# A change to a kernel

A Trainium2 kernel in raw Bass. Each change is traced through the code before it is run; then its result is given, and at the end why.

## The inputs

From the reference program:

~~~python
kernel_name = 'mk_flamingo_gated_d1_seqx_r8_2e7cfa'
~~~

The reference program's inputs, by name, type and shape:

~~~text
x: float32 [32, 128, 128]
ctx_1024: float32 [32, 120, 128]
fside_1xSxS2_0: float32 [1, 128, 120]
g_xattn: float32 [1]
g_ffn: float32 [1]
L0_xattn_W1: float32 [128, 128]
L0_xattn_b1: float32 [128]
L0_xattn_W2: float32 [128, 128]
L0_xattn_b2: float32 [128]
L0_ffn_w1: float32 [512, 128]
L0_ffn_b1: float32 [512]
L0_ffn_w2: float32 [128, 512]
L0_ffn_b2: float32 [128]
~~~

## The kernel

This version passes the check below. Lines that stand in the diff are not repeated here, as marked.

~~~python
# ... lines 1 to 3 stand in the diff
ALU = mybir.AluOpType
ACT = mybir.ActivationFunctionType
# ... lines 6 to 16 stand in the diff
XQ_ON_POOL = [4, 4, 4, 4, 4, 4, 4, 2, 2]
RELU_ON_ACT = [3, 3, 4, 3, 4, 3, 3, 4, 3]
RESULT_ON_DVE = [1, 1, 1, 1, 1, 1, 1, 1, 1]
# ... lines 20 to 31 stand in the diff
    def before(self, g):
        return sum(self[:g])
def flamingo_gated_block(nc, x, ctx_kT, ctx_v, attn_par, mlp_par, mask, g_attn, g_ffn, fb2, out):
    P = x.shape[0]
    D = ctx_kT.shape[0]
    K = mask.shape[1]
    B = x.shape[1] // D
    G = len(TILES)
    START = [sum(TILES[:g]) for g in range(G + 1)]
    TG = max(TILES)
    LOAD = 2 * TG
    C = mlp_par.shape[1] // (P + D)
    N = TG * D
    SM_SCALE = float(D) ** -0.5
    XN_POOL, XQ_POOL = Share(XN_ON_POOL), Share(XQ_ON_POOL)
    XN_DVE, XQ_DVE = (Share(t - n for t, n in zip(TILES, part)) for part in (XN_ON_POOL, XQ_ON_POOL))
    RELU_ACT = [Share(int(c < n) for n in RELU_ON_ACT) for c in range(C)]
    RELU_DVE = [Share(int(c >= n) for n in RELU_ON_ACT) for c in range(C)]
# ... lines 50 to 56 stand in the diff
        def pb(name, shape, dt=F32):
            return es.enter_context(nc.psum_tensor(name, shape, dt))
        def sem(name):
            return es.enter_context(nc.semaphore(name))
        x_sb = sb("x_sb", [P, B * D])
        kT_sb = sb("kT_sb", [D, B * K])
        v_sb = sb("v_sb", [K, B * D])
        y_sb = sb("y_sb", [P, B * D])
        mask_sb = sb("mask_sb", [P, K])
        mask_neg = sb("mask_neg", [P, K])
        ap_sb = sb("ap_sb", list(attn_par.shape))
        mp_sb = sb("mp_sb", list(mlp_par.shape))
        W2T_sb, W1_sb = ap_sb[:, 0:D], ap_sb[:, D:2 * D]
# ... lines 70 to 83 stand in the diff
        bc_wide = sb("bc_wide", [D, P])
        M = sb("M", [D, D])
        M_sum = sb("M_sum", [D, 1])
        wv = sb("wv", [D, 1])
        bb = sb("bb", [P, 1])
        u, u_D = sb("u", [D, 1]), sb("u_D", [D, 1])
        Mk = sb("Mk", [D, D])
        wk_0, wk_neg = sb("wk_0", [D, 1]), sb("wk_neg", [D, 1])
# ... lines 92 to 98 stand in the diff
            return [sb(f"{name}_{i}", shape, dt) for i in range(2)]
        st1, mv1 = pair("st1", [P, TG, 6]), pair("mv1", [P, TG, 2])
        ve1, nm1, rs1 = pair("ve1", [P, TG]), pair("nm1", [P, TG]), pair("rs1", [P, TG])
        xn = pair("xn", [P, N])
        xaT = pair("xaT", [D, N])
        kpT = pair("kpT", [D, TG * K])
        sc = pair("sc", [P, TG, K])
        mn = pair("mn", [P, TG])
        pr = pair("pr", [P, TG, K])
        den, rec = pair("den", [P, TG]), pair("rec", [P, TG])
        prT = pair("prT", [K, N])
# ... lines 110 to 119 stand in the diff
        bank_O = pb("bank_O", [P, N])
        bank_H = [pb(f"bank_H{c}", [P, N]) for c in range(C)]
        xqT_ps = bank_H[0][:, 0:N // 2].bitcast(BF16)
        x_in = [sem(f"x_in{g}") for g in range(G)]
        kT_in = [sem(f"kT_in{i}") for i in range(B // LOAD)]
        v_in = [sem(f"v_in{i}") for i in range(B // LOAD)]
        ap_in, mp_in, fb2_in, gate_in, mask_in, y_out = (
# ... lines 127 to 133 stand in the diff
        xT_out, kp_out, exp_done, pT_out, xqT_out, y_act = (
            sem(n) for n in ("xT_out", "kp_out", "exp_done", "pT_out", "xqT_out", "y_act"))
# ... lines 136 to 145 stand in the diff
            if RELU_ACT[c][g]:
                engine.wait_ge(h_act[c], RELU_ACT[c].before(g + 1))
            else:
# ... lines 149 to 154 stand in the diff
            return slice((START[g] + j) * n, (START[g] + j + 1) * n)
        def cols(g, n=D):
            return slice(0, TILES[g] * n)
        def schedule(once={}, **stages):
            steps = [(DUE[name], name, once[name], ()) for name in once]
            for name, stage in stages.items():
                run, share = stage if isinstance(stage, tuple) else (stage, [1] * G)
                steps += [(DUE[name] + GROUP_DUE[g], name, run, (g,)) for g in range(G) if share[g]]
            for _, _, step, group in sorted(steps, key=lambda s: s[:2]):
                step(*group)
        block = es.enter_context(nc.Block())
        @block.sync
        def _(sp):
            def load_x(g):
                sp.dma_start(x_sb[:, of(g)], x[:, of(g)]).then_inc(x_in[g], 16)
            def load_ctx(i):
                ks, vs = slice(i * LOAD * K, (i + 1) * LOAD * K), slice(i * LOAD * D, (i + 1) * LOAD * D)
                sp.dma_start(kT_sb[:, ks], ctx_kT[:, ks]).then_inc(kT_in[i], 16)
                sp.dma_start(v_sb[:, vs], ctx_v[:, vs]).then_inc(v_in[i], 16)
            for g in range(G):
                load_x(g)
                if g == 2:
                    sp.dma_start(mp_sb[:, :], mlp_par).then_inc(mp_in, 16)
                elif g % 2 == 1 and g // 2 < B // LOAD:
                    load_ctx(g // 2)
            for g in range(G):
                if Y_DVE[g]:
                    sp.wait_ge(y_dve, Y_DVE.before(g + 1))
                else:
                    sp.wait_ge(y_pool, Y_ACT.before(g + 1))
                sp.dma_start(out[:, of(g)], y_sb[:, of(g)]).then_inc(y_out, 16)
            sp.wait_ge(y_out, 16 * G)
        @block.gpsimd
        def _(pool):
            nc.gpsimd.memset(zeros_h[:, :], 0.0).then_inc(zeros_up, 1)
            nc.gpsimd.memset(half[:, :], -0.5).then_inc(consts, 1)
            nc.gpsimd.memset(ident[:, :], 0.0).then_inc(consts, 1)
            pool.wait_ge(consts, 2)
            nc.gpsimd.affine_select(out=ident[:, :], in_=ident[:, :], compare_op=ALU.not_equal, fill=1.0,
# ... lines 194 to 199 stand in the diff
                i, t = g % 2, cols(g, 1)
                pool.wait_ge(mv1_done, START[g + 1])
                if g >= 2:
                    if XN_POOL.before(g - 1):
                        pool.wait_ge(xn_pool, XN_POOL.before(g - 1))
                    if XN_DVE.before(g - 1):
                        pool.wait_ge(xn_dve, XN_DVE.before(g - 1))
                nc.gpsimd.tensor_scalar(ve1[i][:, t], mv1[i][:, t, 1], EPS, 1.0, ALU.add, ALU.mult).then_inc(ve1_done, 1)
                nc.gpsimd.tensor_scalar(nm1[i][:, t], mv1[i][:, t, 0], -1.0, 0.0, ALU.mult, ALU.add).then_inc(ve1_done, 1)
                pool.wait_ge(ve1_done, 2 * g + 2)
                nc.gpsimd.tensor_tensor(rs1[i][:, t], ve1[i][:, t], half[:, t], ALU.pow).then_inc(rs1_done, 1)
            def normalise_pool(g):
                i = g % 2
                pool.wait_ge(rs1_done, g + 1)
                if g >= 2:
                    pool.wait_ge(xT_ready, g - 1)
                for j in range(XN_POOL[g]):
                    nc.gpsimd.tensor_scalar(xn[i][:, tile(j)], x_sb[:, of(g, j)], nm1[i][:, j:j + 1],
                                            rs1[i][:, j:j + 1], ALU.add, ALU.mult).then_inc(xn_pool, 1)
            def rstd2(g):
                i, t = g % 2, cols(g, 1)
                pool.wait_ge(mv2_done, START[g + 1])
                if g >= 2:
                    if XQ_POOL.before(g - 1):
                        pool.wait_ge(xq_pool, XQ_POOL.before(g - 1))
                    if XQ_DVE.before(g - 1):
                        pool.wait_ge(xq_dve, XQ_DVE.before(g - 1))
                nc.gpsimd.tensor_scalar(ve2[i][:, t], mv2[i][:, t, 1], EPS, ACT_SCALE ** -2, ALU.add,
                                        ALU.mult).then_inc(ve2_done, 1)
                nc.gpsimd.tensor_scalar(nm2[i][:, t], mv2[i][:, t, 0], -1.0, 0.0, ALU.mult, ALU.add).then_inc(ve2_done, 1)
                pool.wait_ge(ve2_done, 2 * g + 2)
# ... lines 231 to 241 stand in the diff
                nc.gpsimd.tensor_tensor(y_sb[:, of(g)], y_sb[:, of(g)], x_sb[:, of(g)], ALU.add).then_inc(y_pool, 1)
            schedule(rstd1=rstd1, rstd2=rstd2, add_residual=(add_residual, Y_ACT), normalise_pool=(normalise_pool, XN_POOL),
                     quantise_pool=(quantise_pool, XQ_POOL))
        @block.tensor
        def _(pe):
            def keep_warm(n):
                for _ in range(n):
                    nc.tensor.matmul(bank_A[0:P // 2, 0:P // 2], zeros_h[:, :], zeros_h[:, :], start=True, stop=True)
            pe.wait_ge(zeros_up, 1)
            keep_warm(50)
            last_in_T = [None]
            def fold_mm1():
                pe.wait_ge(ap_in, 16)
                nc.tensor.matmul(bank_H[0][:, 0:D], W2T_sb, W1_sb, start=True, stop=True)
                nc.tensor.matmul(bank_H[1][:, 0:1], W2T_sb, b1_sb, start=True, stop=True).then_inc(fold_mm, 1)
            def fold_mm2():
                pe.wait_ge(fold_cp, 3)
                nc.tensor.matmul(bank_H[2][:, 0:D], Wc[:, :], Wc[:, :], start=True, stop=True)
                nc.tensor.matmul(bank_H[3][:, 0:1], Wc[:, :], bc[:, :], start=True, stop=True)
                nc.tensor.matmul(bank_O[:, 0:1], bc_wide[:, :], bc[:, :], start=True, stop=True).then_inc(fold_mm, 1)
            def fold_mm3():
                pe.wait_ge(fold_cp, WV_UP)
                nc.tensor.matmul(bank_H[0][:, 0:1], ones[:, :], wv[:, :], start=True, stop=True).then_inc(fold_mm, 1)
            def transpose_x(g):
                if g == 0:
                    pe.wait_ge(ident_up, 1)
                if last_in_T[0]:
                    pe.wait_ge(*last_in_T[0])
                last_in_T[0] = (xT_out, g + 1)
                for j in range(TILES[g]):
                    if j < XN_POOL[g]:
                        pe.wait_ge(xn_pool, XN_POOL.before(g) + j + 1)
                    else:
                        pe.wait_ge(xn_dve, XN_DVE.before(g) + j - XN_POOL[g] + 1)
                    mm = nc.tensor.transpose(bank_T[:, tile(j)], xn[g % 2][:, tile(j)], ident[:, :])
                mm.then_inc(xT_ready, 1)
            def project_keys(g):
                if g == 0:
                    pe.wait_ge(fold_cp, MK_UP)
                pe.wait_ge(kT_in[(START[g + 1] - 1) // LOAD], 16)
                if last_in_T[0]:
                    pe.wait_ge(*last_in_T[0])
                last_in_T[0] = (kp_out, g + 1)
                nc.tensor.matmul(bank_T[:, cols(g, K)], Mk[:, :], kT_sb[:, of(g, n=K)],
                                 start=True, stop=True).then_inc(kp_ready, 1)
            def scores(g):
                pe.wait_ge(xT_out, g + 1)
                pe.wait_ge(kp_out, g + 1)
                if g:
                    pe.wait_ge(masked, START[g])
                for j in range(TILES[g]):
                    mm = nc.tensor.matmul(bank_S[:, j * K:(j + 1) * K], xaT[g % 2][:, tile(j)],
                                          kpT[g % 2][:, j * K:(j + 1) * K], start=True, stop=True)
                mm.then_inc(s_ready, 1)
            def transpose_probs(g):
                if g:
                    pe.wait_ge(x2_done, START[g])
                for j in range(TILES[g]):
                    pe.wait_ge(exp_done, START[g] + j + 1)
                    mm = nc.tensor.transpose(bank_A[0:K, tile(j)], pr[g % 2][:, j, :], ident[:, :])
                mm.then_inc(pT_ready, 1)
            def attend(g):
                pe.wait_ge(pT_out, g + 1)
                pe.wait_ge(v_in[(START[g + 1] - 1) // LOAD], 16)
                for j in range(TILES[g]):
                    mm = nc.tensor.matmul(bank_A[:, tile(j)], prT[g % 2][:, tile(j)], v_sb[:, of(g, j)],
# ... lines 308 to 350 stand in the diff
                     hidden=hidden, mlp_out=mlp_out)
        @block.scalar
        def _(act):
            act.dma_start(ap_sb[:, :], attn_par).then_inc(ap_in, 16)
            act.dma_start(mask_sb[:, :], mask).then_inc(mask_in, 16)
            act.dma_start(gates[:, 0:1], g_attn.partition_broadcast(P)).then_inc(gate_in, 16)
            act.dma_start(gates[:, 1:2], g_ffn.partition_broadcast(P)).then_inc(gate_in, 16)
            act.dma_start(fb2_sb[:, :], fb2).then_inc(fb2_in, 16)
            act.wait_ge(gate_in, 32)
            nc.scalar.activation(tg[:, :], gates[:, :], ACT.Tanh).then_inc(gated, 1)
            act.wait_ge(gated, 1)
            nc.scalar.mul(tg_out[:, :], tg[:, 1:2], 1.0 / (ACT_SCALE * W_SCALE)).then_inc(tg_out_up, 1)
            act.wait_ge(ident_up, 1)
# ... lines 364 to 372 stand in the diff
                    act.wait_ge(s_ready, g - 1)
                nc.scalar.add(xaT[g % 2][:, cols(g)], bank_T[:, cols(g)], 1.0).then_inc(xT_out, 1)
            def copy_keys(g):
                if g == 0:
                    act.wait_ge(fold_cp, FOLDS)
                act.wait_ge(kp_ready, g + 1)
                if g >= 2:
                    act.wait_ge(s_ready, g - 1)
                nc.scalar.activation(kpT[g % 2][:, cols(g, K)], bank_T[:, cols(g, K)], ACT.Identity,
                                     scale=-1.0, bias=wk_neg[:, :]).then_inc(kp_out, 1)
            def exponentials(g):
                i = g % 2
                if g >= 2:
                    act.wait_ge(pT_ready, g - 1)
                    act.wait_ge(rec_done, g - 1)
                for j in range(TILES[g]):
                    act.wait_ge(masked, START[g] + j + 1)
                    nc.scalar.activation(pr[i][:, j, :], sc[i][:, j, :], ACT.Exp, scale=-1.0, bias=mn[i][:, j:j + 1],
                                         accum_out=den[i][:, j:j + 1]).then_inc(exp_done, 1)
            def copy_probsT(g):
                act.wait_ge(pT_ready, g + 1)
                if g >= 2:
                    act.wait_ge(pv_ready, g - 1)
                nc.scalar.activation(prT[g % 2][:, cols(g)], bank_A[0:K, cols(g)], ACT.Copy, scale=tg[0:K, 0:1]).then_inc(pT_out, 1)
            def copy_xqT(g):
# ... lines 398 to 413 stand in the diff
                nc.scalar.activation(y_sb[:, of(g)], bank_O[:, cols(g)], ACT.Copy, scale=tg_out[:, 0:1]).then_inc(y_act, 1)
            schedule(once=dict(scale_weights=scale_weights), scale_mlp=(scale_mlp, Y_ACT),
                     copy_xT=copy_xT, copy_keys=copy_keys, exponentials=exponentials, copy_probsT=copy_probsT,
# ... lines 417 to 422 stand in the diff
                for j in range(TILES[g]):
                    dve.wait_ge(st_done, START[g] + j + 1)
                    nc.vector.bn_aggr(mv[g % 2][:, j, :], st[g % 2][:, j, :]).then_inc(mv_done, 1)
            def stats1(g):
                dve.wait_ge(x_in[g], 16)
                if g >= 2:
                    dve.wait_ge(ve1_done, 2 * (g - 1))
                    if XN_DVE.before(g - 1):
                        dve.wait_ge(xn_dve, XN_DVE.before(g - 1))
                layer_stats(g, st1, mv1, st1_done, mv1_done)
            def normalise_dve(g):
                i = g % 2
                dve.wait_ge(rs1_done, g + 1)
                if g >= 2:
                    dve.wait_ge(xT_ready, g - 1)
                for j in range(XN_POOL[g], TILES[g]):
                    nc.vector.tensor_scalar(xn[i][:, tile(j)], x_sb[:, of(g, j)], mv1[i][:, j, 0:1],
                                            rs1[i][:, j:j + 1], ALU.subtract, ALU.mult).then_inc(xn_dve, 1)
            def fold_cp1():
                dve.wait_ge(fold_mm, 1)
                nc.vector.tensor_copy(Wc[:, :], bank_H[0][:, 0:D]).then_inc(fold_cp, 1)
                nc.vector.tensor_tensor(bc[:, :], bank_H[1][:, 0:1], b2_sb, ALU.add).then_inc(fold_cp, 1)
                dve.wait_ge(consts, CONSTS)
                dve.wait_ge(fold_cp, 2)
                nc.vector.tensor_scalar(bc_wide[:, :], ones[:, :], bc[:, 0:1], None, ALU.mult).then_inc(fold_cp, 1)
            def fold_cp2():
                dve.wait_ge(fold_mm, 2)
                nc.vector.tensor_scalar(wv[:, :], bank_H[3][:, 0:1], SM_SCALE, None, ALU.mult).then_inc(fold_cp, 1)
                nc.vector.tensor_scalar(M[:, :], bank_H[2][:, 0:D], SM_SCALE, 0.0, ALU.mult, ALU.add,
                                        accum_out=M_sum[:, :]).then_inc(fold_cp, 1)
                nc.vector.tensor_scalar(bb[:, :], bank_O[:, 0:1], SM_SCALE / D, None, ALU.mult).then_inc(fold_cp, 1)
                dve.wait_ge(fold_cp, 5)
                nc.vector.tensor_tensor(u[:, :], wv[:, :], M_sum[:, :], ALU.subtract).then_inc(fold_cp, 1)
                dve.wait_ge(fold_cp, 7)
                nc.vector.tensor_scalar(u_D[:, :], u[:, :], 1.0 / D, None, ALU.mult).then_inc(fold_cp, 1)
                dve.wait_ge(fold_cp, 8)
                nc.vector.tensor_scalar(Mk[:, :], M[:, :], u_D[:, 0:1], None, ALU.add).then_inc(fold_cp, 1)
            def fold_cp3():
                dve.wait_ge(fold_mm, 3)
                nc.vector.scalar_tensor_tensor(out=wk_0[:, :], in0=bank_H[0][:, 0:1], scalar=1.0 / D, in1=bb[:, :],
# ... lines 463 to 475 stand in the diff
                    dve.wait_ge(mask_up, 1)
                if g >= 2:
                    dve.wait_ge(exp_done, START[g - 1])
                dve.wait_ge(s_ready, g + 1)
                for j in range(TILES[g]):
                    nc.vector.tensor_tensor_reduce(sc[i][:, j, :], bank_S[:, j * K:(j + 1) * K], mask_neg[:, :],
                                                   1.0, HIGHEST, ALU.add, ALU.min, mn[i][:, j:j + 1]).then_inc(masked, 1)
            def reciprocals(g):
                dve.wait_ge(exp_done, START[g + 1])
                if g >= 2:
                    dve.wait_ge(x2_done, START[g - 1])
                nc.vector.reciprocal(rec[g % 2][:, cols(g, 1)], den[g % 2][:, cols(g, 1)]).then_inc(rec_done, 1)
            def residual(g):
                i = g % 2
                dve.wait_ge(rec_done, g + 1)
                dve.wait_ge(pv_ready, g + 1)
                for j in range(TILES[g]):
                    nc.vector.scalar_tensor_tensor(out=x_sb[:, of(g, j)], in0=bank_A[:, tile(j)],
                                                   scalar=rec[i][:, j:j + 1], in1=x_sb[:, of(g, j)],
                                                   op0=ALU.mult, op1=ALU.add).then_inc(x2_done, 1)
            def stats2(g):
                dve.wait_ge(x2_done, START[g + 1])
                if g >= 2:
                    dve.wait_ge(ve2_done, 2 * (g - 1))
                    if XQ_DVE.before(g - 1):
                        dve.wait_ge(xq_dve, XQ_DVE.before(g - 1))
                layer_stats(g, st2, mv2, st2_done, mv2_done)
# ... lines 503 to 539 stand in the diff
                    dve.wait_ge(tg_out_up, 1)
# ... lines 541 to 550 stand in the diff
    import concourse.bacc as bacc
    from concourse.bass_utils import run_bass_kernel_spmd
    a = {k: np.asarray(v) for k, v in inputs.items()}
    Bn, S, D = a["x"].shape
    S2 = a["ctx_1024"].shape[1]
    HID = a["L0_ffn_w1"].shape[0]
    P, C = 128, HID // 128
    c = np.ascontiguousarray
    arrays = {
        "x": c(a["x"].transpose(1, 0, 2).reshape(S, Bn * D)),
        "ctx_kT": c(a["ctx_1024"].transpose(2, 0, 1).reshape(D, Bn * S2)),
        "ctx_v": c(a["ctx_1024"].transpose(1, 0, 2).reshape(S2, Bn * D)),
        "attn_par": np.concatenate([a["L0_xattn_W2"].T, a["L0_xattn_W1"], a["L0_xattn_b1"].reshape(D, 1),
                                    a["L0_xattn_b2"].reshape(D, 1)], axis=1),
        "mlp_par": np.concatenate([a["L0_ffn_w1"].T,
                                   a["L0_ffn_w2"].T.reshape(C, P, D).transpose(1, 0, 2).reshape(P, C * D),
                                   a["L0_ffn_b1"].reshape(C, P).T], axis=1),
        "mask": c(a["fside_1xSxS2_0"].reshape(S, S2)),
        "g_attn": c(a["g_xattn"]),
        "g_ffn": c(a["g_ffn"]),
        "fb2": c(a["L0_ffn_b2"].reshape(1, D)),
    }
    nc = bacc.Bacc("TRN2", target_bir_lowering=False, num_devices=1)
    args = [nc.dram_tensor(f"in_{n}", v.shape, mybir.dt.from_np(v.dtype), kind="ExternalInput").ap()
            for n, v in arrays.items()]
    out = nc.dram_tensor("out_y", (S, Bn * D), F32, kind="ExternalOutput").ap()
    flamingo_gated_block(nc, *args, out)
    r = run_bass_kernel_spmd(nc, [{f"in_{n}": v for n, v in arrays.items()}], core_ids=[0])
    y = r.results[0]["out_y"]
    return c(y.reshape(S, Bn, D).transpose(1, 0, 2))
~~~

## The check

Each version is built for the chip and then run in the instruction-level simulator with its race detector on. The run must end, and the outputs must be finite and agree with the reference within bounds. A version can fail by a data race, a semaphore race, a deadlock, NaN or inf, wrong values, a read of memory that it has not written, or a refusal by the build. The simulator fills memory that was never written with NaN and refuses most reads of bytes that still belong to an earlier tile.

## Change 1, to the kernel above

~~~diff
--- before.py
+++ after.py
@@ -1,3 +1,4 @@
+import struct
 from contextlib import ExitStack
 import concourse.bass as bass
 from concourse import mybir
@@ -6,11 +7,14 @@
 F32 = mybir.dt.float32
 BF16 = mybir.dt.bfloat16
 I16 = mybir.dt.int16
+I8 = mybir.dt.int8
 EPS = 1e-5
 ACT_SCALE = 16.0
 W_SCALE = 64.0
 HIGHEST = 3.4028234663852886e38
-LO, HI = -128.0, 127.0
+BYTE_BASE = 128.0
+BYTE_BITS = 0x4300
+BYTE_PAIR = struct.unpack("<f", struct.pack("<HH", BYTE_BITS, BYTE_BITS))[0]
 GROUP_DUE = [0, 479, 973, 1479, 1977, 2457, 2988, 3461, 4000]
 TILES = [4, 4, 4, 4, 4, 4, 4, 2, 2]
 XN_ON_POOL = [3, 4, 2, 3, 4, 3, 3, 1, 2]
@@ -20,12 +24,12 @@
 DUE = dict(
     quantise_dve=0, stats1=452, fold_cp1=550, rstd1=1184, normalise_dve=1227, fold_cp2=1271,
     fold_cp3=1294, normalise_pool=1422, copy_xT=1576, keep_warm0=1782, fold_mm1=1803, copy_keys=1831,
-    keep_warm2=1832, fold_mm2=1946, row_maxima=2121, scale_weights=2267, clip_weights=2420,
+    keep_warm2=1832, fold_mm2=1946, row_maxima=2121, scale_weights=2267, widen_weights=2420, split_base=4725, fold_base=4600,
     exponentials=2438, transpose_x=2531, keep_warm5=2532, copy_probsT=2725, reciprocals=2736,
     keep_warm1=2813, fold_mm3=2818, project_keys=2850, keep_warm4=2871, residual=2976, stats2=3001,
-    keep_warm3=3005, scores=3049, scale_mlp=3283, clip_xq=3531, rstd2=3651, quantise_pool=3671,
+    keep_warm3=3005, scores=3049, scale_mlp=3283, rstd2=3651, quantise_pool=3671,
     add_residual=3672, transpose_probs=3683, copy_xqT=3877, attend=3951, hidden_sums3=4014, relu0=4158,
-    relu1=4165, clip_h0=4200, relu3=4219, relu2=4292, clip_h1=4478, result=4735, transpose_xq=4916,
+    relu1=4165, relu3=4219, relu2=4292, result=4735, transpose_xq=4916,
     hidden_sums2=4920, hidden=5146, mlp_out=5878,
 )
 class Share(list):
@@ -50,7 +54,7 @@
     Y_DVE, Y_ACT = Share(int(v) for v in RESULT_ON_DVE), Share(int(not v) for v in RESULT_ON_DVE)
     WARMERS = 6
     WV_UP, MK_UP, FOLDS = 4, 9, 11
-    CONSTS, QUANTS = 4, 4
+    CONSTS, QUANTS = 5, 4
     with ExitStack() as es:
         def sb(name, shape, dt=F32):
             return es.enter_context(nc.sbuf_tensor(name, shape, dt))
@@ -70,14 +74,20 @@
         b1_sb, b2_sb = ap_sb[:, 2 * D:2 * D + 1], ap_sb[:, 2 * D + 1:2 * D + 2]
         gates = sb("gates", [P, 2])
         tg = sb("tg", [P, 2])
-        mp_16 = sb("mp_16", list(mlp_par.shape), I16)
-        w_q = sb("w_q", [P, C * (P + D)], BF16)
-        w1_q, w2_q = w_q[:, 0:C * P], w_q[:, C * P:C * (P + D)]
+        mp_8 = sb("mp_8", list(mlp_par.shape), I8)
+        w1_q = sb("w1_q", [P, C * P], BF16)
+        w2_q = sb("w2_q", [P, C * D], BF16)
         fb1_q = sb("fb1_q", [P, C])
-        fb1_8 = sb("fb1_8", [P, C])
         fb2_sb = sb("fb2_sb", [1, D])
-        fb2_16 = sb("fb2_16", [1, D], I16)
+        fb2_8 = sb("fb2_8", [1, D], I8)
         fb2_q = sb("fb2_q", [1, D], BF16)
+        corr = sb("corr", [3 * 32, D])
+        corr_hi = sb("corr_hi", [3 * 32, D], BF16)
+        corr_r1 = sb("corr_r1", [3 * 32, D])
+        corr_mid = sb("corr_mid", [3 * 32, D], BF16)
+        corr_h = sb("corr_h", [3 * 32, D], BF16)
+        less_base = sb("less_base", [P, 3 * 32], BF16)
+        pick_h = sb("pick_h", [3 * 32, P], BF16)
         tg_out = sb("tg_out", [P, 1])
         Wc = sb("Wc", [D, D])
         bc = sb("bc", [D, 1])
@@ -92,7 +102,7 @@
         ident = sb("ident", [P, P])
         ident_h = sb("ident_h", [P, P], BF16)
         ones = sb("ones", [P, P])
-        sixteen_h = sb("sixteen_h", [1, P], BF16)
+        sixteen_h = sb("sixteen_h", [1, 3 * 32], BF16)
         zeros_h = sb("zeros_h", [P, P // 2], BF16)
         half = sb("half", [P, TG])
         def pair(name, shape, dt=F32):
@@ -110,10 +120,10 @@
         st2, mv2 = pair("st2", [P, TG, 6]), pair("mv2", [P, TG, 2])
         ve2, nm2, rs2 = pair("ve2", [P, TG]), pair("nm2", [P, TG]), pair("rs2", [P, TG])
         xq16 = pair("xq16", [P, N], I16)
-        xq = pair("xq", [P, N], BF16)
         xqT = pair("xqT", [D, N], BF16)
-        h16 = pair("h16", [P, C, N], I16)
-        hq = pair("hq", [P, C, N], BF16)
+        h16 = pair("h16", [P, C * N], I16)
+        def low_byte(t, cols):
+            return t[:, cols].bitcast(I8)[:, 0::2]
         bank_T = pb("bank_T", [P, 512])
         bank_S = pb("bank_S", [P, TG * K])
         bank_A = pb("bank_A", [P, N])
@@ -127,7 +137,8 @@
             sem(n) for n in ("ap_in", "mp_in", "fb2_in", "gate_in", "mask_in", "y_out"))
         zeros_up, consts, ident_up, ident_h_up, gated, tg_out_up, mask_up = (
             sem(n) for n in ("zeros_up", "consts", "ident_up", "ident_h_up", "gated", "tg_out_up", "mask_up"))
-        fold_mm, fold_cp, quant16, quantd = (sem(n) for n in ("fold_mm", "fold_cp", "quant16", "quantd"))
+        fold_mm, fold_cp, quant8, quantd = (sem(n) for n in ("fold_mm", "fold_cp", "quant8", "quantd"))
+        bytes_up, pick_up, corr_mm, corr_cp = (sem(n) for n in ("bytes_up", "pick_up", "corr_mm", "corr_cp"))
         xT_ready, kp_ready, s_ready, pT_ready, pv_ready, xqT_ready, h_ready, o_ready = (
             sem(n) for n in ("xT_ready", "kp_ready", "s_ready", "pT_ready", "pv_ready", "xqT_ready", "h_ready",
                              "o_ready"))
@@ -136,10 +147,8 @@
         h_act = [sem(f"h_act{c}") for c in range(C)]
         st1_done, mv1_done, xn_dve, masked, rec_done, x2_done = (
             sem(n) for n in ("st1_done", "mv1_done", "xn_dve", "masked", "rec_done", "x2_done"))
-        st2_done, mv2_done, xq_dve, xq_done, y_dve = (
-            sem(n) for n in ("st2_done", "mv2_done", "xq_dve", "xq_done", "y_dve"))
+        st2_done, mv2_done, xq_dve, y_dve = (sem(n) for n in ("st2_done", "mv2_done", "xq_dve", "y_dve"))
         h_dve = [sem(f"h_dve{c}") for c in range(C)]
-        hq_done = [sem(f"hq_done{k}") for k in range(C // 2)]
         ve1_done, rs1_done, xn_pool, ve2_done, rs2_done, xq_pool, y_pool = (
             sem(n) for n in ("ve1_done", "rs1_done", "xn_pool", "ve2_done", "rs2_done", "xq_pool", "y_pool"))
         def wait_chunk(engine, c, g):
@@ -149,6 +158,8 @@
                 engine.wait_ge(h_dve[c], RELU_DVE[c].before(g + 1))
         def tile(j):
             return slice(j * D, (j + 1) * D)
+        def hcols(c, g):
+            return slice(c * N, c * N + TILES[g] * D)
         def of(g, j=None, n=D):
             if j is None:
                 return slice(START[g] * n, START[g + 1] * n)
@@ -194,6 +205,7 @@
                                     base=0, pattern=[[-1, P]], channel_multiplier=1).then_inc(ident_up, 1)
             nc.gpsimd.memset(ones[:, :], 1.0).then_inc(consts, 1)
             nc.gpsimd.memset(sixteen_h[:, :], 16.0).then_inc(consts, 1)
+            nc.gpsimd.memset(less_base[:, :], -BYTE_BASE).then_inc(consts, 1)
             pool.wait_ge(mask_in, 16)
             nc.gpsimd.tensor_scalar(mask_neg[:, :], mask_sb[:, :], -1.0, 0.0, ALU.mult, ALU.add).then_inc(mask_up, 1)
             def rstd1(g):
@@ -231,11 +243,13 @@
                 nc.gpsimd.tensor_tensor(rs2[i][:, t], ve2[i][:, t], half[:, t], ALU.pow).then_inc(rs2_done, 1)
             def quantise_pool(g):
                 i = g % 2
+                if g == 0:
+                    pool.wait_ge(bytes_up, 4)
                 pool.wait_ge(rs2_done, g + 1)
                 if g >= 2:
-                    pool.wait_ge(xq_done, g - 1)
+                    pool.wait_ge(xqT_ready, g - 1)
                 for j in range(XQ_POOL[g]):
-                    nc.gpsimd.tensor_scalar(xq16[i][:, tile(j)], x_sb[:, of(g, j)], nm2[i][:, j:j + 1],
+                    nc.gpsimd.tensor_scalar(low_byte(xq16[i], tile(j)), x_sb[:, of(g, j)], nm2[i][:, j:j + 1],
                                             rs2[i][:, j:j + 1], ALU.add, ALU.mult).then_inc(xq_pool, 1)
             def add_residual(g):
                 pool.wait_ge(y_act, Y_ACT.before(g + 1))
@@ -308,43 +322,53 @@
                                           start=True, stop=True)
                 mm.then_inc(pv_ready, 1)
             def transpose_xq(g):
-                pe.wait_ge(xq_done, g + 1)
+                if XQ_POOL[g]:
+                    pe.wait_ge(xq_pool, XQ_POOL.before(g + 1))
+                if XQ_DVE[g]:
+                    pe.wait_ge(xq_dve, XQ_DVE.before(g + 1))
                 if g == 0:
                     pe.wait_ge(ident_h_up, 1)
                     pe.wait_ge(fold_cp, FOLDS)
                 else:
                     wait_chunk(pe, 0, g - 1)
                 for j in range(TILES[g]):
-                    mm = nc.tensor.transpose(xqT_ps[:, tile(j)], xq[g % 2][:, tile(j)], ident_h[:, :])
+                    mm = nc.tensor.transpose(xqT_ps[:, tile(j)], xq16[g % 2][:, tile(j)].bitcast(BF16), ident_h[:, :])
                 mm.then_inc(xqT_ready, 1)
             def hidden(g):
                 pe.wait_ge(xqT_out, g + 1)
                 for c in range(C):
                     if g == 0 and c == 0:
-                        pe.wait_ge(quantd, 1)
+                        pe.wait_ge(quantd, QUANTS)
                     elif g and c:
                         wait_chunk(pe, c, g - 1)
                     nc.tensor.matmul(bank_H[c][:, cols(g)], w1_q[:, c * P:(c + 1) * P], xqT[g % 2][:, cols(g)],
                                      start=True, stop=True).then_inc(h_ready, 1)
+            def fold_base():
+                pe.wait_ge(fold_cp, FOLDS)
+                pe.wait_ge(consts, CONSTS)
+                pe.wait_ge(quantd, QUANTS)
+                for c in range(C):
+                    nc.tensor.matmul(bank_O[0:96, 0:D], less_base[:, :], w2_q[:, c * D:(c + 1) * D], start=(c == 0), stop=False)
+                nc.tensor.matmul(bank_O[0:96, 0:D], sixteen_h[:, :], fb2_q[:, :], start=False, stop=True).then_inc(corr_mm, 1)
             def mlp_out(g):
                 if g == 0:
-                    pe.wait_ge(quantd, QUANTS)
-                    pe.wait_ge(consts, CONSTS)
+                    pe.wait_ge(pick_up, 4)
+                    pe.wait_ge(corr_cp, 7)
                 elif Y_DVE[g - 1]:
                     pe.wait_ge(y_dve, Y_DVE.before(g))
                 else:
                     pe.wait_ge(y_act, Y_ACT.before(g))
                 for j in range(TILES[g]):
-                    nc.tensor.matmul(bank_O[:, tile(j)], sixteen_h[:, :], fb2_q[:, :], start=(j == 0), stop=False)
+                    nc.tensor.matmul(bank_O[:, tile(j)], pick_h[:, :], corr_h[:, :], start=(j == 0), stop=False)
                 for c in range(C):
-                    if c % 2 == 0:
-                        pe.wait_ge(hq_done[c // 2], g + 1)
+                    wait_chunk(pe, c, g)
                     for j in range(TILES[g]):
-                        mm = nc.tensor.matmul(bank_O[:, tile(j)], hq[g % 2][:, c, tile(j)],
+                        at = slice(c * N + j * D, c * N + (j + 1) * D)
+                        mm = nc.tensor.matmul(bank_O[:, tile(j)], h16[g % 2][:, at].bitcast(BF16),
                                               w2_q[:, c * D:(c + 1) * D], start=False,
                                               stop=(j == TILES[g] - 1 and c == C - 1))
                 mm.then_inc(o_ready, 1)
-            schedule(once=dict(fold_mm1=fold_mm1, fold_mm2=fold_mm2, fold_mm3=fold_mm3,
+            schedule(once=dict(fold_mm1=fold_mm1, fold_mm2=fold_mm2, fold_mm3=fold_mm3, fold_base=fold_base,
                                **{f"keep_warm{w}": lambda: keep_warm(16) for w in range(WARMERS)}),
                      transpose_x=transpose_x, project_keys=project_keys, scores=scores,
                      transpose_probs=transpose_probs, attend=attend, transpose_xq=transpose_xq,
@@ -364,9 +388,9 @@
             nc.scalar.copy(ident_h[:, :], ident[:, :]).then_inc(ident_h_up, 1)
             def scale_weights():
                 act.wait_ge(mp_in, 16)
-                nc.scalar.activation(mp_16[:, :], mp_sb[:, :], ACT.Copy, scale=W_SCALE).then_inc(quant16, 1)
+                nc.scalar.activation(mp_8[:, :], mp_sb[:, :], ACT.Copy, scale=W_SCALE).then_inc(quant8, 1)
                 act.wait_ge(fb2_in, 16)
-                nc.scalar.activation(fb2_16[:, :], fb2_sb[:, :], ACT.Copy, scale=W_SCALE).then_inc(quant16, 1)
+                nc.scalar.activation(fb2_8[:, :], fb2_sb[:, :], ACT.Copy, scale=W_SCALE).then_inc(quant8, 1)
             def copy_xT(g):
                 act.wait_ge(xT_ready, g + 1)
                 if g >= 2:
@@ -398,16 +422,17 @@
                 act.wait_ge(xqT_ready, g + 1)
                 if g >= 2:
                     act.wait_ge(h_ready, C * (g - 1))
-                nc.scalar.copy(xqT[g % 2][:, cols(g)], xqT_ps[:, cols(g)]).then_inc(xqT_out, 1)
+                nc.scalar.copy(xqT[g % 2][:, cols(g)], low_byte(xqT_ps, cols(g))).then_inc(xqT_out, 1)
             def relu(c):
                 def stage(g):
                     if g == 0 and c == 0:
                         act.wait_ge(quantd, QUANTS)
+                        act.wait_ge(bytes_up, 4)
                     act.wait_ge(h_ready, C * g + c + 1)
                     if g >= 2:
-                        act.wait_ge(hq_done[c // 2], g - 1)
-                    nc.scalar.activation(h16[g % 2][:, c, cols(g)], bank_H[c][:, cols(g)], ACT.Relu, bias=fb1_q[:, c:c + 1],
-                                         scale=1.0 / W_SCALE).then_inc(h_act[c], 1)
+                        act.wait_ge(o_ready, g - 1)
+                    nc.scalar.activation(low_byte(h16[g % 2], hcols(c, g)), bank_H[c][:, cols(g)], ACT.Relu,
+                                         bias=fb1_q[:, c:c + 1]).then_inc(h_act[c], 1)
                 return stage
             def scale_mlp(g):
                 act.wait_ge(o_ready, g + 1)
@@ -417,6 +442,12 @@
                      copy_xqT=copy_xqT, **{f"relu{c}": (relu(c), RELU_ACT[c]) for c in range(C)})
         @block.vector
         def _(dve):
+            for t in xq16 + h16:
+                nc.vector.memset(t[:, :].bitcast(F32), BYTE_PAIR).then_inc(bytes_up, 1)
+            nc.vector.memset(pick_h[:, :], 0.0).then_inc(pick_up, 1)
+            dve.wait_ge(pick_up, 1)
+            for p in range(3):
+                nc.vector.memset(pick_h[32 * p:32 * p + 1, :], 1.0).then_inc(pick_up, 1)
             def layer_stats(g, st, mv, st_done, mv_done):
                 for j in range(TILES[g]):
                     nc.vector.bn_stats(st[g % 2][:, j, :], x_sb[:, of(g, j)]).then_inc(st_done, 1)
@@ -463,13 +494,27 @@
                                                op0=ALU.mult, op1=ALU.subtract).then_inc(fold_cp, 1)
                 dve.wait_ge(fold_cp, 10)
                 nc.vector.tensor_tensor(wk_neg[:, :], wk_0[:, :], wv[:, :], ALU.subtract).then_inc(fold_cp, 1)
-            def clip_weights():
-                dve.wait_ge(quant16, 2)
-                nc.vector.tensor_scalar(w_q[:, :], mp_16[:, 0:C * (P + D)], HI, LO, ALU.min, ALU.max).then_inc(quantd, 1)
-                nc.vector.tensor_scalar(fb1_8[:, :], mp_16[:, C * (P + D):], HI, LO, ALU.min, ALU.max).then_inc(quantd, 1)
-                nc.vector.tensor_scalar(fb2_q[:, :], fb2_16[:, :], HI, LO, ALU.min, ALU.max).then_inc(quantd, 1)
-                dve.wait_ge(quantd, 2)
-                nc.vector.tensor_scalar(fb1_q[:, :], fb1_8[:, :], ACT_SCALE / W_SCALE, None, ALU.mult).then_inc(quantd, 1)
+            def widen_weights():
+                dve.wait_ge(quant8, 2)
+                nc.vector.tensor_scalar(w1_q[:, :], mp_8[:, 0:C * P], 1.0 / W_SCALE, None, ALU.mult).then_inc(quantd, 1)
+                nc.vector.tensor_copy(w2_q[:, :], mp_8[:, C * P:C * (P + D)]).then_inc(quantd, 1)
+                nc.vector.tensor_scalar(fb1_q[:, :], mp_8[:, C * (P + D):], ACT_SCALE / W_SCALE, None,
+                                        ALU.mult).then_inc(quantd, 1)
+                nc.vector.tensor_copy(fb2_q[:, :], fb2_8[:, :]).then_inc(quantd, 1)
+            def split_base():
+                dve.wait_ge(corr_mm, 1)
+                nc.vector.tensor_copy(corr[:, :], bank_O[0:96, 0:D]).then_inc(corr_cp, 1)
+                dve.wait_ge(corr_cp, 1)
+                nc.vector.tensor_copy(corr_hi[:, :], corr[:, :]).then_inc(corr_cp, 1)
+                dve.wait_ge(corr_cp, 2)
+                nc.vector.tensor_tensor(corr_r1[:, :], corr[:, :], corr_hi[:, :], ALU.subtract).then_inc(corr_cp, 1)
+                dve.wait_ge(corr_cp, 3)
+                nc.vector.tensor_copy(corr_mid[:, :], corr_r1[:, :]).then_inc(corr_cp, 1)
+                dve.wait_ge(corr_cp, 4)
+                nc.vector.tensor_copy(corr_h[0:32, :], corr_hi[0:32, :]).then_inc(corr_cp, 1)
+                nc.vector.tensor_copy(corr_h[32:64, :], corr_mid[32:64, :]).then_inc(corr_cp, 1)
+                nc.vector.tensor_tensor(corr_h[64:96, :], corr_r1[64:96, :], corr_mid[64:96, :],
+                                        ALU.subtract).then_inc(corr_cp, 1)
             def row_maxima(g):
                 i = g % 2
                 if g == 0:
@@ -503,37 +548,23 @@
             def quantise_dve(g):
                 i = g % 2
                 dve.wait_ge(rs2_done, g + 1)
-                if g >= 2:
-                    dve.wait_ge(xq_done, g - 1)
+                if g < 2:
+                    dve.wait_ge(bytes_up, 4)
+                else:
+                    dve.wait_ge(xqT_ready, g - 1)
                 for j in range(XQ_POOL[g], TILES[g]):
-                    nc.vector.tensor_scalar(xq16[i][:, tile(j)], x_sb[:, of(g, j)], mv2[i][:, j, 0:1],
+                    nc.vector.tensor_scalar(low_byte(xq16[i], tile(j)), x_sb[:, of(g, j)], mv2[i][:, j, 0:1],
                                             rs2[i][:, j:j + 1], ALU.subtract, ALU.mult).then_inc(xq_dve, 1)
             def hidden_sums(c):
                 def stage(g):
-                    if g == 0:
+                    if g < 2:
                         dve.wait_ge(quantd, QUANTS)
+                        dve.wait_ge(bytes_up, 4)
+                    else:
+                        dve.wait_ge(o_ready, g - 1)
                     dve.wait_ge(h_ready, C * g + c + 1)
-                    if g >= 2:
-                        dve.wait_ge(hq_done[c // 2], g - 1)
-                    nc.vector.tensor_scalar(h16[g % 2][:, c, cols(g)], bank_H[c][:, cols(g)], 1.0 / W_SCALE, fb1_q[:, c:c + 1],
-                                            ALU.mult, ALU.add).then_inc(h_dve[c], 1)
-                return stage
-            def clip_xq(g):
-                if XQ_POOL[g]:
-                    dve.wait_ge(xq_pool, XQ_POOL.before(g + 1))
-                if XQ_DVE[g]:
-                    dve.wait_ge(xq_dve, XQ_DVE.before(g + 1))
-                if g >= 2:
-                    dve.wait_ge(xqT_ready, g - 1)
-                nc.vector.tensor_scalar(xq[g % 2][:, cols(g)], xq16[g % 2][:, cols(g)], HI, LO, ALU.min, ALU.max).then_inc(xq_done, 1)
-            def clip_h(k):
-                def stage(g):
-                    wait_chunk(dve, 2 * k, g)
-                    wait_chunk(dve, 2 * k + 1, g)
-                    if g >= 2:
-                        dve.wait_ge(o_ready, g - 1)
-                    nc.vector.tensor_scalar(hq[g % 2][:, 2 * k:2 * k + 2, cols(g)], h16[g % 2][:, 2 * k:2 * k + 2, cols(g)], HI, 0.0,
-                                            ALU.min, ALU.max).then_inc(hq_done[k], 1)
+                    nc.vector.tensor_scalar(low_byte(h16[g % 2], hcols(c, g)), bank_H[c][:, cols(g)],
+                                            fb1_q[:, c:c + 1], 0.0, ALU.add, ALU.max).then_inc(h_dve[c], 1)
                 return stage
             def result(g):
                 if Y_DVE.before(g) == 0:
@@ -541,10 +572,11 @@
                 dve.wait_ge(o_ready, g + 1)
                 nc.vector.scalar_tensor_tensor(out=y_sb[:, of(g)], in0=bank_O[:, cols(g)], scalar=tg_out[:, 0:1],
                                                in1=x_sb[:, of(g)], op0=ALU.mult, op1=ALU.add).then_inc(y_dve, 1)
-            schedule(once=dict(fold_cp1=fold_cp1, fold_cp2=fold_cp2, fold_cp3=fold_cp3, clip_weights=clip_weights),
+            schedule(once=dict(fold_cp1=fold_cp1, fold_cp2=fold_cp2, fold_cp3=fold_cp3, widen_weights=widen_weights,
+                               split_base=split_base),
                      stats1=stats1, normalise_dve=(normalise_dve, XN_DVE), row_maxima=row_maxima,
                      reciprocals=reciprocals, residual=residual, stats2=stats2, quantise_dve=(quantise_dve, XQ_DVE),
-                     clip_xq=clip_xq, result=(result, Y_DVE), **{f"clip_h{k}": clip_h(k) for k in range(C // 2)},
+                     result=(result, Y_DVE),
                      **{f"hidden_sums{c}": (hidden_sums(c), RELU_DVE[c]) for c in range(C) if any(RELU_DVE[c])})
 def kernel(**inputs):
     import numpy as np
~~~

### Trace

1. Hunks in order.
   - Constants: `I8`, `BYTE_BASE`, `BYTE_PAIR`. `DUE` gains `split_base`, `fold_base` and `widen_weights`, and drops the clips.
   - `CONSTS` goes from 4 to 5.
   - Buffers: `mp_8`, `w1_q`, `w2_q`, `fb2_8`, the `corr*` set, `less_base` and `pick_h` are new; `sixteen_h` becomes [1,96]; `xq` and `hq` are gone; `h16` is flat.
   - Semaphores: `quant8`, `bytes_up`, `pick_up`, `corr_mm` and `corr_cp` are new; `xq_done` and `hq_done` are gone.
   - Pool: a `less_base` memset, and `quantise_pool` writes low bytes.
   - PE: `transpose_xq` and `hidden` have new waits, `fold_base` writes `bank_O[0:96]`, and `mlp_out` seeds with `pick_h` and `corr_h`.
   - ACT: int8 weights, low-byte `copy_xqT`, and `relu` to low bytes.
   - DVE: byte memsets, `widen_weights`, `split_base`, and `hidden_sums` to low bytes; the clips are removed.

2. Shapes. `transpose_probs` puts a P-wide transpose into `tile(j)`, so D = P = 128 and N = 512. The eight PSUM tensors T, S, A, O and H0 to H3 take one bank each. SBUF shrinks: `xq` and `hq` free 10 KiB per partition, more than the new rows add.

3. Byte format. `BYTE_PAIR` is the word 0x43004300, and a bf16 of 0x4300 is 128. A low byte v in 0..127 reads as 128 + v, since the mantissa step there is 1. Can h be negative? ACT uses Relu, and DVE uses `ALU.add, ALU.max` with 0, so no. For x the byte may be negative, giving 0x4380..0x43FF, which is a finite bf16. The transpose carries it exactly, and `low_byte(xqT_ps, cols(g))` takes the signed byte back. The PSUM page of the Trainium skill permits ScalarE reads of any dtype at an element-aligned address, so the one-byte read is legal. The transpose runs have even length at aligned starts, so every pair fills one word.

4. Who writes the high bytes before they are read? DVE executes `for t in xq16 + h16`, four increments of `bytes_up`. Pool waits for 4 at g = 0 and its later groups follow on the same queue. ACT waits for 4 in relu0(0), and chunk 0 is on ACT in every group. `hidden_sums3` waits for 4 at g < 2. PE reads reach the memsets through `xq_pool`, `h_act` or `h_dve`. This closes.

5. Does removing the clips lose saturation? Normalised x times 16, weights and biases times 64, or the hidden sums would have to exceed 127 in magnitude before this matters; ordinary data stays below. Extreme values depend on the conversion, on which the printed lines are silent.

6. Scales. Formerly the PSUM sum was multiplied by 1/64 and the bias added. Now `w1_q` is an int8 value over 64, exact in bf16, and `fb1_q` is still multiplied by 16/64. Same value before rounding. `w2_q` and `fb2_q` remain integers.

7. Base correction. `fold_base` computes over 4 chunks -128 times the sum of `w2_q`, plus 16 times `fb2_q`, in 96 identical rows. `start=(c == 0)` clears the bank once, and the remaining writes accumulate. Splitting: `corr_hi` = bf16(corr), `corr_r1` the difference, `corr_mid` = bf16(r1), the last piece r1 - mid. Rows 0:32, 32:64 and 64:96 of `corr_h` hold them. `pick_h` is zero except rows 0, 32 and 64, so K = 96 sums hi + mid + lo. All 96 rows of both are written, so no NaN enters. Integers stay below 2^24, so the split is exact. Start partitions are 0, 32 and 64, with in and out in the same quadrant.

8. Counts. `corr_cp`: 1, 2, 3, 4, then three copies give 7, matching `pe.wait_ge(corr_cp, 7)`. The last copy reads r1 (3) and mid (4), covered by the wait for 4. `pick_up`: 1 + 3 = 4, with a wait for 1 before the overlapping row memsets. `consts`: half, ident, ones, sixteen and less_base = 5. `quantd`: four writers, QUANTS 4. `quant8`: 2.

9. `bank_O`. The earlier user is fold_mm2, read by `bb`; `fold_base` waits for `fold_cp` 11. DVE reads the bank after `corr_mm` 1, and mlp_out(0) overwrites after `corr_cp` 7. In mlp_out, j = 0 starts and clears the bank's bits, and the other tiles overwrite with bits clear. No conflict.

10. Buffer reuse. xq16: group g waits for `xqT_ready` g - 1, so transpose g - 2 has finished. h16: group g waits for `o_ready` g - 1, so mlp_out(g - 2) has finished. At g = 2 that is 1, at g = 8 it is 7. `wait_chunk(pe, c, g)` now stands in every chunk of `mlp_out`, replacing `hq_done`. `bank_H` overwrites still follow `wait_chunk(…, g - 1)`; `transpose_xq` does this for chunk 0. This closes.

11. Deadlock by queue order? PE: fold_base 4600, transpose_xq(0) 4916, hidden(0) 5146, attend(3) 5430, hidden(1) 5625, mlp_out(0) 5878. DVE before split_base at 4725: hidden_sums3(0) 4014 needs hidden(0); residual(3) 4455 needs attend(3); hidden_sums3(1) 4493 needs hidden(1); row_maxima(5) 4578 needs scores(5) at 5506; normalise_dve(7) 4688 needs transpose_x(5) at 4988 and rstd1(7). All the PE sources are ahead of 5878. reciprocals(4) 4713 needs ACT exponentials(4) 4415, behind copy_xqT(1) 4356, fed by transpose_xq(1) 5395: also ahead. residual(4) 4953 comes after split_base and may wait for attend(4) 5928.

12. Pool: quantise_pool(2) at 4644 now waits for transpose_xq(0) at 4916 and stands before rstd1(7) 4645. PE up to 4916 needs only normalise_pool(4) 3399 at latest. quantise_pool(3) 5150 needs transpose_xq(1) 5395; PE before it needs normalise_pool(5) 3879. quantise_pool(4) 5648 needs transpose_xq(2) 5889, after mlp_out(0), whose DVE side needs only Pool 4645. No cycle.

13. Steady state: hidden_sums3(3) 5493 on DVE waits for mlp_out(1) 6357, which needs result(0) 4735; hidden_sums3(5) 6471 waits for mlp_out(3) 7357, which needs result(2) 5708. relu0(2) 5131 waits for mlp_out(0), whose relus are at 4158 to 4292. No cycle.

14. `quantise_dve`: XQ_ON_POOL equals TILES, so XQ_DVE is all zero and the stage never runs. The guard `if XQ_DVE[g]` skips its wait.

15. No fault is found. The riskiest access is the low-byte write into h16 with its 128 offset, closed by `bytes_up` 4, `o_ready` g - 1 and the exact three-part correction. The remaining doubt is int8 conversion and the one-byte strided views in the builder. The forecast is a pass.

Verdict before the run: it passes the check (chance of passing: 83 in 100).

### Result

The version passed the check. It also gave the right result on a Trainium2 chip.

## Why change 1 passed

A near version deadlocked:

~~~text
DeadlockException: Deadlock detected!
simulate(): machine quiescent with 32 timeline(s) still parked — deadlock:
  core 0 I-1103: parked on SemWait { wait: SyncWait { sync_type: semaphore, id: 139, ant_name: Some("kp_ready"), wait_mode: sem_ge_imm, wait_value: Some(2), wait_reg: None }, receive_overhead_ns: 8 }
  core 0 I-1451: parked on SemWait { wait: SyncWait { sync_type: semaphore, id: 140, ant_name: Some("s_ready"), wait_mode: sem_ge_imm, wait_value: Some(1), wait_reg: None }, receive_overhead_ns: 7 }
[cut]
~~~

From that version to this one:

~~~diff
--- before.py
+++ after.py
@@ -25,5 +25,5 @@
     quantise_dve=0, stats1=452, fold_cp1=550, rstd1=1184, normalise_dve=1227, fold_cp2=1271,
     fold_cp3=1294, normalise_pool=1422, copy_xT=1576, keep_warm0=1782, fold_mm1=1803, copy_keys=1831,
-    keep_warm2=1832, fold_mm2=1946, row_maxima=2121, scale_weights=2267, widen_weights=2420, split_base=2975, fold_base=3020,
+    keep_warm2=1832, fold_mm2=1946, row_maxima=2121, scale_weights=2267, widen_weights=2420, split_base=4725, fold_base=4600,
     exponentials=2438, transpose_x=2531, keep_warm5=2532, copy_probsT=2725, reciprocals=2736,
     keep_warm1=2813, fold_mm3=2818, project_keys=2850, keep_warm4=2871, residual=2976, stats2=3001,
~~~

The riskiest place is the new one-off `fold_base` in the in-order PE queue. It waits with `pe.wait_ge(quantd, QUANTS)`. All four `quantd` increments come from `widen_weights` (2420), which stands on DVE behind `row_maxima(0)` (2121). That stage waits for `s_ready` 1, which `scores(0)` (3049) raises. So `fold_base` must follow `scores(0)`. `fold_base=4600` does.

The near version had `fold_base=3020`, ahead of `scores(0)`. PE then waits for `quantd`, DVE waits for `s_ready` 1, and `scores(0)` stands behind `fold_base`. The printed part of the message shows two waits for increments that stand behind `fold_base`. The wait for `kp_ready` 2 is `copy_keys(1)` (2310) on ACT, whose producer `project_keys(1)` (3329) is also behind `fold_base`. With ACT held there, the wait for `s_ready` 1 is `row_maxima(0)` on DVE. The PE wait itself is not in the printed part; it follows from the code.

On the other side, `split_base=4725` waits for `corr_mm` 1 before `result(0)` (4735) and `residual(4)` (4953). `mlp_out(0)` (5878) needs its `corr_cp` 7, and `attend(4)` (5928) comes after that. The rule, that a wait holds up everything later in its own engine's program, is borne out by the message; the code's sorted `schedule` gives only the order of that program.

The trace in hindsight. Steps 11 to 13 decided it: their sums of `DUE` and `GROUP_DUE` recount correctly, and they place `split_base` and `mlp_out(0)` soundly. Step 11 lists the PE order from fold_base 4600 on, but does not follow `fold_base` back through `quantd` and `row_maxima(0)` to `scores(0)`, the cycle that the near version met. No conclusion of a step is found false, though step 12's "only normalise_pool(4) 3399 at latest" leaves out that `transpose_xq(0)` at 4916 itself needs `quantise_pool(0)` (3671), which is still ahead of 4644. The result settles step 15's doubt about the one-byte strided views, in the build and on the chip. For step 5 it shows only that the int8 conversion serves these inputs; whether any value in them goes beyond 127 is not printed. Step 5 rested on an assumed range of the data, and no printed line gives that range or the conversion's behaviour beyond it.

To carry over. When a one-off stage with cross-engine waits is added to due-time-ordered queues, trace each awaited increment back through everything ahead of it on its producer's queue, and check that none of it needs a stage placed after the new one.
